# A change to a kernel

A Trainium2 kernel in raw Bass for eight cores. Each change is traced through the code before it is run; then its result is given, and at the end why.

## The inputs

From the reference program:

~~~python
kernel_name = 'mk_seq_preln_d1_jaxref_2048_329c16'
~~~

The reference program's inputs, by name, type and shape, before any split over the cores:

~~~text
L0_attn_hidden_states: float32 [4, 2048, 2048]
L0_attn_in_proj_w: float32 [5152, 2048]
L0_attn_conv_w: float32 [3072, 4]
L0_attn_conv_b: float32 [3072]
L0_attn_dt_bias: float32 [32]
L0_attn_A_log: float32 [32]
L0_attn_D: float32 [32]
L0_attn_ssm_norm_w: float32 [2048]
L0_attn_out_proj_w: float32 [2048, 2048]
L0_attn_input_ln_w: float32 [2048]
L0_attn_post_ln_w: float32 [2048]
L0_attn_gate_w: float32 [8192, 2048]
L0_attn_up_w: float32 [8192, 2048]
L0_attn_down_w: float32 [2048, 8192]
L0_ffn_w_gate: float32 [8192, 2048]
L0_ffn_w_up: float32 [8192, 2048]
L0_ffn_w_down: float32 [2048, 8192]
~~~

## The kernel

This version passes the check below. Parts that the changes do not touch are left out, as marked.

~~~python
import numpy as np
import concourse.bass as bass
import concourse.mybir as mybir
from concourse.bass_utils import run_bass_kernel_spmd
from concourse.alu_op_type import AluOpType as OP
F32 = mybir.dt.float32
BF16 = mybir.dt.bfloat16
I32 = mybir.dt.int32
I16 = mybir.dt.int16
AF = mybir.ActivationFunctionType
AX = mybir.AxisListType
D = 2048
T = 1024
# ... lines 14 to 31 left out
ROT = [[] for _ in range(112)]
# ... lines 33 to 37 left out
INPUTS = (
    ("xT", [D, TN]), ("xprevT", [D, TN]), ("winT", [41, 128, 2048]),
    ("woutT", [16, 128, 2048]), ("wgT", [64, 128, 2048]),
    ("wuT", [64, 128, 2048]), ("wdT", [16, 128, 8192]),
# ... lines 42 to 63 left out
PLACES = (
# ... lines 65 to 79 left out
    ("xt7", 164, 128, 2048, F32), ("xt8", 172, 128, 2048, F32),
    ("sq0", 124, 128, 512, F32), ("sq1", 126, 128, 512, F32),
    ("rscr", 128, 32, T, F32), ("rdtv", 132, 32, T, F32),
    ("rL", 136, 32, T, F32), ("rwl", 140, 32, T, F32),
    ("wxp", 144, 128, 2048, BF16), ("xb", 148, 128, 8 * T, BF16),
    ("wr0", 164, 128, 2048, BF16), ("wr1", 168, 128, 2048, BF16),
    ("wr2", 172, 128, 2048, BF16), ("wr3", 176, 128, 2048, BF16),
    ("rg0", 180, 128, 1028, BF16), ("rg1", 182.0625, 128, 1028, BF16),
    ("rg2", 184.125, 128, 1028, BF16), ("expL", 186.25, 96, T, F32),
    ("H", 190.25, 128, 1024, F32), ("lnt0", 194.25, 128, 512, F32),
    ("lnt1", 196.25, 128, 512, F32), ("ddiag", 198.25, 128, 2048, BF16),
    ("zeros32", 202.25, 32, Q, F32), ("xtp1", 124, 128, 1024, BF16),
    ("cs", 32, 128, 16 * T, BF16), ("P", 64, 128, 128, F32),
    ("bsw", 68, 128, 4 * T, BF16), ("lfl", 76, 24, 32 * Q, BF16),
    ("cc", 84, 128, 16 * T, BF16), ("ya", 116, 128, 16 * T, BF16),
    ("L3", 116, 32, 3 * T, BF16), ("wl2", 144, 32, 2 * T, BF16),
    ("pexp", 126, 64, 128, F32), ("selblk", 76, 96, 2048, F32),
    ("xtb1", 180, 128, 1024, BF16), ("wl3", 182, 96, T, BF16),
    ("onesel", 184, 24, 1024, BF16),
    ("e0", 186.25, 128, 512, BF16), ("e1", 187.25, 128, 512, BF16),
    ("gt0", 188.25, 128, 512, BF16), ("gt1", 189.25, 128, 512, BF16),
    ("Hb0", 194.25, 128, 1024, BF16), ("Hb1", 196.25, 128, 1024, BF16),
    ("wxt0", 0, 128, 2048, BF16), ("wxt1", 4, 128, 2048, BF16),
    ("tmpH", 8, 128, 512, F32), ("sqr0", 10, 128, 512, F32), ("sqr1", 12, 128, 512, F32),
    ("wo4", 148, 128, 2048, BF16), ("wo5", 152, 128, 2048, BF16),
    ("wo6", 156, 128, 2048, BF16), ("wo7", 160, 128, 2048, BF16),
# ... lines 106 to 112 stand in the diff
    ("wd1", 37, 128, 2048, BF16), ("wd2", 41, 128, 2048, BF16),
    ("wd3", 45, 128, 2048, BF16), ("g4", 113, 128, 16 * T, BF16),
    ("wg0", 181, 128, 2048, BF16), ("wu0", 185, 128, 2048, BF16),
    ("wg1", 189, 128, 2048, BF16), ("wu1", 177, 128, 2048, BF16),
# ... lines 117 to 122 stand in the diff
    ("p5t0", 191, 128, 512, F32), ("p5t1", 193, 128, 512, F32),
    ("xqt0", 44, 128, 512, F32), ("xqt1", 46, 128, 512, F32),
    ("run0", 195, 128, 512, F32), ("run1", 197, 128, 512, F32),
    ("dg1", 199, 128, 512, F32), ("scbc0", 201, 128, 512, F32),
    ("part0", 36, 128, 512, F32), ("part1", 38, 128, 512, F32),
    ("scbc1", 40, 128, 512, F32), ("cols", 48, 128, 128, F32),
    ("tqg0", 32, 128, 2048, BF16), ("tqu0", 36, 128, 2048, BF16),
    ("tqg1", 40, 128, 2048, BF16), ("tqu1", 44, 128, 2048, BF16),
    ("wt0", 177, 128, 1024, F32), ("wt1", 181, 128, 1024, F32),
    ("wt2", 185, 128, 1024, F32), ("wt3", 189, 128, 1024, F32),
    ("utmp", 193, 128, 512, F32),
    ("stg0", 195, 128, T, BF16), ("stg1", 197, 128, T, BF16),
    ("gsbc0", 201, 128, 512, F32), ("gsbc1", 199, 128, 512, F32),
    ("z8", 49, 128, 64 * T, BF16),
    ("td", 0, 128, 16 * 1024, BF16),
    ("maxc", 32, 128, 128, F32),
    ("qt0", 36, 128, 512, I16), ("qt1", 37, 128, 512, I16),
    ("dg2", 38, 128, 512, F32),
    ("zbc0", 40, 128, 512, F32), ("zbc1", 42, 128, 512, F32),
    ("ebc0", 44, 128, 512, F32), ("ebc1", 46, 128, 512, F32),
    ("fdw0", 177, 128, 1024, F32), ("fdw1", 181, 128, 1024, F32),
    ("fdw2", 185, 128, 1024, F32), ("fdw3", 189, 128, 1024, F32),
        ("h2t0", 197, 128, 512, F32), ("h2t1", 199, 128, 512, F32),
    ("tmp7", 201, 128, 512, F32),
)
GROUPS = ([("dt" if k < 0 else "xb", k, 0, n) for n in range(2) for k in range(-1, 8)]
# ... lines 149 to 152 left out
FIRST = {}
# ... lines 154 to 158 left out
OUT = [x for m in range(22) for x in ((m, 0), (m - 6, 1)) if 0 <= x[0] < 16]
# ... lines 160 to 167 left out
class Prog:
    def __init__(self):
# ... lines 170 to 175 left out
        self.pb = [nc.alloc_psum_tensor(f"pb{i}", [128, 512], F32) for i in range(8)]
# ... lines 177 to 179 left out
        for n, _, s in CAST_CONSTS:
# ... lines 181 to 184 left out
        b["hal"] = nc.alloc_sbuf_tensor("c_hal", [128, 48], BF16)
        b["tail"] = nc.alloc_sbuf_tensor("c_tail", [128, 24], BF16)
        b["le"] = nc.alloc_sbuf_tensor("c_le", [32, 8], F32)
        b["abc3"] = nc.alloc_sbuf_tensor("c_abc3", [128, 16], F32)
        b["onesm"] = nc.alloc_sbuf_tensor("c_onesm", [128, 128], F32)
        base = (nc.sbuf_base + 63) // 64 * 64
        for n, kb, p, c, dt in PLACES:
            b[n] = nc.alloc_sbuf_tensor_at(n, [p, c], dt, offset=base + int(kb * KB))
        self.b = {n: t[:] for n, t in b.items()}
        self.sems = {}
    def s(self, name):
        if name not in self.sems:
            self.sems[name] = self.nc.alloc_semaphore(name)
        return self.sems[name]
    def bar(self, e, c):
        e.drain().then_inc(self.s("stage"), 1)
        e.wait_ge(self.s("stage"), 5 * c.up("stage"))
    def sync_program(self, e):
        b, h, s, c = self.b, self.h, self.s, Count()
        for n, _, _ in CONSTS:
            e.dma_start(out=b[n], in_=h[n]).then_inc(s("const_ld"), 16)
        e.wait_ge(s("const_ld"), 16 * len(CONSTS))
        self.bar(e, c)
        self.sync_mixer(e)
        e.wait_ge(s("rs_norm4"), 32)
# ... lines 210 to 215 stand in the diff
        for j in range(64, 384):
            self.sync_mean(e, j)
        for m in range(16):
            e.wait_ge(s("dn_ev"), 96 + 2 * (m + 1))
            e.dma_start(out=h["sch2"][m * 128:(m + 1) * 128, :], in_=b["r2a"][:, m * T:(m + 1) * T]).then_inc(s("h2_st"), 16)
        e.wait_ge(s("gu_mm"), 128)
        for i in range(256):
            m, q = divmod(i, 4)
            if i == 3:
                e.wait_ge(s("p5_nrm"), 32)
            if i >= 4:
                e.wait_ge(s("q_w"), i - 3)
            e.dma_start(out=b[f"wt{i % 4}"], in_=h["fgT" if q < 2 else "fuT"][m, :, (q % 2) * 1024:(q % 2 + 1) * 1024]).then_inc(s(f"tw_ld{i % 4}"), 16)
        io = self.down_io()
        for i in range(8 * len(VISITS)):
            m, q = VISITS[i // 8][0], i % 8
            if i < 4:
                e.wait_ge(s("q_w"), 253 + i)
            else:
                e.wait_ge(s("q_td"), i - 3)
            e.dma_start(out=b[f"fdw{i % 4}"], in_=h["fdT"][m, :, q * 1024:(q + 1) * 1024]).then_inc(s(f"tw_ld{i % 4}"), 16)
            if i == 4:
                e.wait_ge(s("z_st1"), 16 * 64)
                e.wait_ge(s("ev_g"), 128)
                self.sync_h2(e, 0)
# ... lines 241 to 261 left out
    def sync_h2(self, e, g):
        m, n0 = self.group(g)
        e.dma_start(out=self.b[f"h2t{g % 2}"], in_=self.h["sch2"][m * 128:(m + 1) * 128, n0:n0 + 512]).then_inc(self.s(f"h2_ld{g % 2}"), 16)
    def sync_down(self, e, x):
        s = self.s
        _, kind, g = x
# ... lines 268 to 270 left out
        else:
            m, n0 = self.group(g)
            e.wait_ge(s("d_out"), g + 1)
            e.dma_start(out=self.h["outT"][m * 128:(m + 1) * 128, n0:n0 + 512], in_=self.b[f"h2t{g % 2}"]).then_inc(s(f"out_st{g % 2}"), 16)
# ... lines 275 to 283 left out
    def sync_mixer(self, e):
        b, h, s = self.b, self.h, self.s
        for q in range(16):
# ... lines 287 to 289 left out
            elif q == 13:
                e.wait_ge(s("x_nrm"), 32)
            elif q == 15:
# ... lines 293 to 306 left out
            for k in range(3):
                e.dma_start(out=b["lfl"][3 * i + k:3 * i + k + 1, :].rearrange("p (h q) -> p h q", h=32),
                            in_=b["L3"][0:32, k * T + i * Q:k * T + i * Q + Q]).then_inc(s("lfl_ld"), 16)
        e.wait_ge(s("cv_out"), len(UNITS))
        for par in range(2):
            e.dma_start(out=b["bsw"][64 * par:64 * par + 64, :],
                        in_=b["xb"][64 - 64 * par:128 - 64 * par, 4 * T:8 * T]).then_inc(s("bsw_ld"), 16)
        e.wait_ge(s("wl_sp"), 3)
        for k in range(2):
            e.dma_start(out=b["wl3"][32 + 32 * k:64 + 32 * k, :], in_=b["wl2"][0:32, k * T:(k + 1) * T]).then_inc(s("wl3_ld"), 16)
        e.wait_ge(s("sc_y"), 64)
        for i, (m, n) in enumerate(OUT):
            if i >= 3:
                e.wait_ge(s("op_ev"), i - 2)
            e.dma_start(out=b[f"lnl{i % 3}"], in_=h["scln"][m * 128:(m + 1) * 128, 512 * n:512 * n + 512]).then_inc(s(f"lnl_ld{i % 3}"), 16)
    def sync_ln_store(self, e, i):
        n, m = divmod(i, 16)
        e.wait_ge(self.s("ln_rd"), i + 1)
        e.dma_start(out=self.h["scln"][m * 128:(m + 1) * 128, 512 * n:512 * n + 512],
                    in_=self.b[f"lnt{i % 2}"]).then_inc(self.s(f"ln_st{i % 2}"), 16)
    def gpsimd_program(self, e):
        b, h, s, c = self.b, self.h, self.s, Count()
        for n, src, _ in CAST_CONSTS + CAST_PLACED:
            e.dma_start(out=b[n], in_=h[src]).then_inc(s("const_ldg"), 16)
        e.wait_ge(s("const_ldg"), 16 * len(CAST_CONSTS + CAST_PLACED))
        self.bar(e, c)
# ... lines 333 to 350 stand in the diff
            for par in range(2):
# ... lines 352 to 357 stand in the diff
        e.dma_start(out=b["wdt"].rearrange("p (j c) -> p j c", j=16),
                    in_=h["winT"][40].rearrange("p (j c) -> p j c", j=16)[:, :, 0:32]).then_inc(s("wres_a"), 16)
        for k in range(8):
            e.dma_start(out=b["wres"][:, k * 2048:(k + 1) * 2048], in_=h["winT"][16 + k]).then_inc(s("wres_a" if k < 3 else "wres_b"), 16)
        for i in range(32):
            n, m = divmod(i, 16)
            if m == 0:
                e.wait_ge(s("st_rr"), 3 + n)
            e.wait_ge(s("x_sub"), 32 + i + 1)
            if i >= 2:
                e.wait_ge(s(f"ln_st{i % 2}"), 16 * (i // 2))
            q = 8 + i // 4
            e.tensor_tensor(b[f"lnt{i % 2}"], b[f"xt{XT[q]}"][:, (m % 4) * 512:(m % 4 + 1) * 512], b["rr"],
                            OP.mult).then_inc(s("ln_rd"), 1)
        e.wait_ge(s("ln_rd"), 32)
        e.wait_ge(s("x_nrm"), 64)
        for k in range(4):
            self.gpsimd_ring(e, k)
        e.wait_ge(s("rw_L"), 2)
        e.wait_ge(s("rw_w"), 2)
        e.wait_ge(s("x_nrm"), 64)
        self.gpsimd_split(e, b["rL"], [b["L3"][:, k * T:(k + 1) * T] for k in range(3)], "L3_sp")
        for k in range(4, 20):
            self.gpsimd_ring(e, k)
        e.wait_ge(s("cv_out"), len(UNITS))
        e.dma_start(out=b["onesel"], in_=h["onesel"]).then_inc(s("osel_ld"), 16)
        self.gpsimd_split(e, b["rwl"], [b["wl3"][0:32, :]] + [b["wl2"][:, k * T:(k + 1) * T] for k in range(2)], "wl_sp")
        for k in range(20, 36):
            self.gpsimd_ring(e, k)
        e.wait_ge(s("wT_cp"), 2)
        e.wait_ge(s("ip_mm"), len(GROUPS))
        for i in range(NCH - 1):
            e.wait_ge(s("xt_cp"), 9 + i)
            if i >= 2:
                e.wait_ge(s("sc_st"), 2 * (i - 1))
            self.weighted(e, f"xtb{i % 2}", i, f"wxt{i % 2}").then_inc(s("sc_wx"), 1)
        for j in range(16):
            self.gpsimd_ssm(e, 0, j)
        e.wait_ge(s("sc_ymm"), 64)
        for k in range(36, 40):
# ... lines 398 to 405 stand in the diff
        return f"wo{(k - 32) % 8}"
    def gpsimd_ring(self, e, k):
        s = self.s
        if 4 <= k < 36:
            p = k - 4
            e.wait_ge(s("ip_mm"), FIRST[("c", p, 1, 1)] + 1 if p < 16 else FIRST[("z", p - 16, 1, 1)] + 1)
        if k >= 40:
            e.wait_ge(s("op_mm"), OUT.index((k - 40, 1)) + 1)
        src = self.h["winT"][24 + k if k < 16 else k - 16] if k < 32 else self.h["woutT"][k - 32]
        e.dma_start(out=self.b[self.ring(k)], in_=src).then_inc(s(f"{self.ring(k)}_ld"), 16)
    def gpsimd_split(self, e, src, parts, done):
        b, s = self.b, self.s
        for k, p in enumerate(parts):
            e.tensor_copy(p, src).then_inc(s(done), 1)
            e.drain()
            if k < 2:
# ... lines 422 to 427 stand in the diff
        y = b["ya"][:, j * T + 512 * n:j * T + 512 * n + 512]
        e.tensor_scalar(y, y, b["ssmw"][:, j:j + 1], None, OP.mult).then_inc(s("y_sc"), 1)
    def tensor_program(self, e):
        b, s, c, pb = self.b, self.s, Count(), self.pb
        self.bar(e, c)
        self.tensor_mixer(e)
        for qt in range(4):
            for m in range(16):
                e.wait_ge(s(f"gu_ld{m % 2}"), 32 * (8 * qt + m // 2 + 1))
                for ni, (n0, nsz) in enumerate(HALVES):
                    g = 32 * qt + 2 * m + ni
                    if g < 2:
                        e.wait_ge(s("rs_norm4"), 16 * (ni + 1))
                    else:
                        e.wait_ge(s("gu_ev"), g - 1)
                    for p, w in ((0, "wg"), (1, "wu")):
                        for j in range(16):
                            i = e.matmul(pb[p + 4 * ni][:, 0:512], b[f"{w}{m % 2}"][:, j * 128:(j + 1) * 128],
                                         b["rms2"][:, j * T + n0:j * T + n0 + 512], start=(j == 0), stop=(j == 15))
                    i.then_inc(s("gu_mm"), 1)
            for m in range(16):
                e.wait_ge(s(f"wd_ld{m % 4}"), 16 * (4 * qt + m // 4 + 1))
                for ni, (n0, nsz) in enumerate(HALVES):
                    g = 32 * qt + 2 * m + ni
                    if g >= 2:
                        e.wait_ge(s("dn_ev"), g - 1)
                    for j in range(16):
                        if m == 0:
                            e.wait_ge(s("gu_ev"), 32 * qt + 2 * j + ni + 1)
# ... lines 457 to 465 stand in the diff
            e.wait_ge(s(f"z_st{par}"), 16 * 64)
        for k in range(64):
            self.tensor_h64max(e, k, 0)
        self.tensor_tokrow(e, c, "dg2")
        self.tensor_tokrow(e, c, "dg2")
        for k in range(4):
            self.tensor_h64(e, 64 + k, 0)
        g = 0
        for v, (m, ns) in enumerate(VISITS):
            for n in ns:
                if g >= 2:
                    e.wait_ge(s("d_ps"), g - 1)
                if n:
                    e.wait_ge(s("zq"), 128)
                for j in range(64):
                    if j % 8 == 0:
                        e.wait_ge(s("q_td"), 8 * v + j // 8 + 1)
                    if v == 0:
                        if j < 60:
                            self.tensor_h64(e, 68 + j, 0)
                        e.wait_ge(s("zq"), j + 1)
                    p = (8 * v + j // 8) % 16
                    i = e.matmul(pb[4 + g % 2][:, 0:512], b["td"][:, p * 1024 + (j % 8) * 128:p * 1024 + (j % 8) * 128 + 128],
                                 b["z8"][:, j * T + n * 512:j * T + n * 512 + 512], start=(j == 0), stop=(j == 63))
                    if j % 8 == 7 and n == ns[-1]:
                        i.then_inc(s("t_d"), 1)
                    elif j == 63:
                        i.then_inc(s("d_mm"), 1)
                    if 1 <= v < EARLY and j % 4 == 3:
                        for kind, u in ROT[16 * (v - 1) + j // 4]:
                            if kind == "max":
                                self.tensor_h64max(e, 128 + u, 512)
                            elif kind == "quant":
                                self.tensor_h64(e, 192 + u, 512)
                            else:
                                self.tensor_tokrow(e, c, "dg2")
                g += 1
        self.bar(e, c)
# ... lines 504 to 517 stand in the diff
        for ni, (n0, nsz) in enumerate(HALVES):
            e.wait_ge(s("p5_nrm"), 16 * (ni + 1))
            for ip in range(16):
                g = 16 * ni + ip
                if g == 0:
                    e.wait_ge(s("l5_rd"), 1)
                if g >= 4:
                    e.wait_ge(s("h1_cp"), g - 3)
                for j, k in enumerate(sorted(range(16), key=lambda k: -H16[ip, k])):
                    o = 0 if H16[ip, k] > 0 else 128
                    i = e.matmul(pb[g % 4][:, 0:512], b["h128pm"][:, o:o + 128],
                                 b["ln2"][:, k * T + n0:k * T + n0 + 512], start=(j == 0), stop=(j == 15))
                i.then_inc(s("h1_mm"), 1)
                if g == 2:
                    self.tensor_means(e)
                if g == 17:
                    self.tensor_tokmax(e, c, "run0", "h1_max", 4)
                if g == 18:
                    self.tensor_tokrow(e, c, "dg1")
                if g == 20:
                    self.tensor_tokrow(e, c, "dg1")
    def tensor_tokmax(self, e, c, run, ready, n):
        s = self.s
        e.wait_ge(s(ready), n)
        if c.at("tk_row"):
            e.wait_ge(s("tk_cp"), c.at("tk_row"))
# ... lines 544 to 547 left out
    def tensor_tokrow(self, e, c, diag):
# ... lines 549 to 553 left out
        e.matmul(self.pb[6][:, 0:512], self.b["onesm"], self.b[diag][:, 0:512], start=True, stop=True).then_inc(s("tk_row"), 1)
    def tensor_gu6(self, e, c):
        b, s, pb = self.b, self.s, self.pb
        for m in range(65):
            if m < 64:
                for ni, (n0, nsz) in enumerate(HALVES):
                    for wi, tq in enumerate(("tqg", "tqu")):
# ... lines 561 to 574 left out
                        for j in range(16):
                            i = e.matmul(pb[wi + 2 * ni][:, 0:512], b[f"{tq}{m % 2}"][:, j * 128:(j + 1) * 128],
                                         b["xq"][:, j * T + n0:j * T + n0 + 512], start=(j == 0), stop=(j == 15))
# ... lines 578 to 582 left out
    def tensor_h128(self, e, m):
        b, s, pb = self.b, self.s, self.pb
        for ni, (n0, nsz) in enumerate(HALVES):
# ... lines 586 to 588 left out
            e.matmul(pb[4 + ni][:, 0:512], b["h128pm"][:, 0:128], b[f"stg{m % 2}"][:, n0:n0 + 512],
                     start=True, stop=True).then_inc(s("h128_mm"), 1)
    def tensor_h64(self, e, u, n0):
        b, s, pb = self.b, self.s, self.pb
        k = u % 64
        self.tensor_h64bank(e, u)
        e.matmul(pb[u % 4][:, 0:512], b["h64d"], b["z8"][:, k * T + n0:k * T + n0 + 512],
                 start=True, stop=True).then_inc(s("h64_mm"), 1)
    def tensor_h64max(self, e, u, n0):
        b, s, pb = self.b, self.s, self.pb
        tb, q = divmod(u % 64, 16)
        self.tensor_h64bank(e, u)
        for k in range(4):
            o = (4 * q + k) * T + n0 + tb * 128
# ... lines 603 to 609 left out
        b, s, pb = self.b, self.s, self.pb
# ... lines 611 to 642 left out
    def tensor_sums(self, e, hn, m0, m1):
        b, s, pb = self.b, self.s, self.pb
# ... lines 645 to 647 left out
        for m in range(m0, m1):
# ... lines 649 to 651 left out
            e.matmul(pb[pa][:, 0:512], b["onesm"], b[f"xt{XT[q]}"][:, (m % 4) * 512:(m % 4 + 1) * 512],
                     start=(m == 0), stop=(m == 15))
            e.wait_ge(s("x_sq"), i + 1)
            e.matmul(pb[pq][:, 0:512], b["onesm"], b[f"sq{i % 2}"], start=(m == 0), stop=(m == 15)).then_inc(s("st_mm"), 1)
    def tensor_groups(self, e, g0, g1):
        b, s, pb = self.b, self.s, self.pb
        for g in range(g0, g1):
# ... lines 659 to 670 left out
            for j in range(16):
# ... lines 672 to 674 left out
                elif kind == "xb":
# ... lines 676 to 701 left out
        b, s, pb = self.b, self.s, self.pb
# ... lines 703 to 712 left out
    def tensor_cscale(self, e, k):
# ... lines 714 to 717 left out
        elif k == 0:
# ... lines 719 to 723 left out
    def tensor_scan(self, e):
        b, s, pb = self.b, self.s, self.pb
        last = len(GROUPS)
        e.wait_ge(s("ip_ev"), last - 2)
# ... lines 728 to 736 left out
        self.tensor_groups(e, last - 2, last - 1)
        self.tensor_bc(e, 0)
        self.tensor_groups(e, last - 1, last)
# ... lines 740 to 758 left out
        b, s, pb = self.b, self.s, self.pb
# ... lines 760 to 773 left out
        b, s, pb = self.b, self.s, self.pb
# ... lines 775 to 788 left out
    def tensor_y(self, e, i, g):
        b, s, pb = self.b, self.s, self.pb
# ... lines 791 to 794 left out
        elif k == 0:
# ... lines 796 to 823 left out
                             b[f"wxt{i % 2}"][:, g * 256 + par * 128:g * 256 + par * 128 + 128], start=True, stop=True)
        x.then_inc(s("sc_st"), 1)
    def tensor_rs(self, e, j):
        s = self.s
        e.wait_ge(s("rs_sq"), j + 1)
        if j == 16:
            e.wait_ge(s("rs_sd"), 1)
        e.matmul(self.pb[6][:, 0:512], self.b["onesm"], self.b[f"sqr{j % 2}"], start=(j % 16 == 0),
                 stop=(j % 16 == 15)).then_inc(s("rs_mm"), 1)
    def tensor_outproj(self, e):
        b, s, pb = self.b, self.s, self.pb
        e.wait_ge(s("sc_y"), 64)
        rs = 16
        for g, (m, n) in enumerate(OUT):
            if g >= 3:
                e.wait_ge(s("op_ev"), g - 2)
            if n == 0:
                w = self.ring(32 + m)
                e.wait_ge(s(f"{w}_ld"), 16 * (9 + m // 8 if w[:2] == "wr" else m // 8 + 1))
            e.wait_ge(s("y_sc"), 16 * (n + 1))
            w = self.ring(32 + m)
            for j in range(16):
                i = e.matmul(pb[g % 3][:, 0:512], b[w][:, j * 128:(j + 1) * 128],
                             b["ya"][:, j * T + 512 * n:j * T + 512 * n + 512], start=(j == 0), stop=(j == 15))
            i.then_inc(s("op_mm"), 1)
            for _ in range(4):
# ... lines 850 to 864 stand in the diff
        e.memset(b["zeros32"], 0.0)
        e.memset(b["onesb"], 1.0)
        e.memset(b["onesm"], 1.0)
        e.memset(b["magic"][:, 0:1], MAGIC)
        e.memset(b["magic"][:, 1:2], -MAGIC)
        e.memset(b["magic"][:, 2:3], EPS)
        e.memset(b["magic"][:, 3:4], EPS * EPS)
        self.bar(e, c)
        e.wait_ge(s("aexp"), 1)
        e.tensor_single_scalar(b["aexp"], b["aexp"], -1.0, OP.mult)
        self.vector_mixer(e)
        for qt in range(4):
            for m in range(16):
                for ni, (n0, nsz) in enumerate(HALVES):
                    g = 32 * qt + 2 * m + ni
                    e.wait_ge(s("gu_silu"), g + 1)
                    if qt and m == 0:
                        e.wait_ge(s("dn_mm"), 32 * qt)
                    e.tensor_tensor(b["g4"][:, m * T + n0:m * T + n0 + 512], b[f"stile{ni}"], pb[1 + 4 * ni][:, 0:512], OP.mult).then_inc(s("gu_ev"), 1)
                if qt == 0:
                    e.wait_ge(s(f"p4_ld{m % 2}"), 16 * (m // 2 + 1))
                    r2 = b["r2a"][:, m * T:(m + 1) * T]
                    e.tensor_tensor(r2, r2, b[f"p3x{m % 2}"], OP.add).then_inc(s("p4_add"), 1)
            for m in range(16):
                for ni, (n0, nsz) in enumerate(HALVES):
                    e.wait_ge(s("dn_mm"), 32 * qt + 2 * m + ni + 1)
                    r2 = b["r2a"][:, m * T + n0:m * T + n0 + 512]
                    e.tensor_tensor(r2, r2, pb[2 + ni][:, 0:512], OP.add).then_inc(s("dn_ev"), 1)
# ... lines 893 to 920 left out
    def vector_rot(self, e, c, w):
        b = self.b
        for kind, u in ROT[w]:
            if kind == "max":
                self.vector_zmax(e, 1, u)
            elif kind == "quant":
                self.vector_zpr(e, 1, u)
        if w == 48:
            self.vector_diag(e, "dg2", self.vector_zscale(e, c, 1)[0])
        if w == 51:
            self.vector_tokrow(e, c, b["zbc1"])
            self.vector_diag(e, "dg2", b["cols"][:, 52:56])
        if w == 53:
            self.vector_tokrow(e, c, b["ebc1"])
    def vector_means(self, e):
        b, s, abc = self.b, self.s, self.b["abc3"]
        e.wait_ge(s("p0_act"), 384)
        for w in range(3):
            src = b["p0colA"][:, 128 * w:128 * w + 128] if w < 2 else b["p0colB"]
            i = e.reduce_sum(b["p0tot"][:, w:w + 1], src, axis=AX.X)
        i.then_inc(s("p0_tot"), 1)
        e.wait_ge(s("p0_sum"), 1)
        e.tensor_scalar(abc[:, 6:9], self.pb[6][:, 0:3], float(np.float32(1.0 / (8192.0 * 2048.0))), EPS, OP.mult, OP.max)
        e.drain()
        e.tensor_single_scalar(abc[:, 0:3], abc[:, 6:9], 0.5, OP.mult)
        e.tensor_single_scalar(abc[:, 3:6], abc[:, 6:9], -0.5, OP.mult)
        e.tensor_single_scalar(abc[:, 9:10], abc[:, 8:9], -1.0, OP.mult)
        e.reciprocal(abc[:, 10:11], abc[:, 8:9])
        e.reciprocal(abc[:, 12:14], abc[:, 6:8])
# ... lines 950 to 956 stand in the diff
            e.drain()
            e.tensor_tensor(sq, mean, mean, OP.mult)
            e.drain()
            x = e.scalar_tensor_tensor(rstd, pb[ni][:, 0:512], 1.0 / 2048.0, sq, OP.mult, OP.subtract)
            x.then_inc(s("l5_var"), 1)
        e.drain().then_inc(s("l5_rd"), 1)
        for ni in range(2):
            e.wait_ge(s("l5_sd"), ni + 1)
            e.reciprocal(b["rb"][:, ni * 512:ni * 512 + 512], b["rb"][:, ni * 512:ni * 512 + 512])
            e.drain()
            if ni == 0:
                for m in range(16):
                    self.vector_ln2(e, 0, m)
                self.vector_means(e)
    def vector_ln2(self, e, ni, m):
        b, n0 = self.b, 512 * ni
        e.tensor_tensor(b[f"p5t{m % 2}"], b["r2a"][:, m * T + n0:m * T + n0 + 512], b["mb"][:, n0:n0 + 512], OP.subtract)
        e.drain()
        e.tensor_tensor(b["ln2"][:, m * T + n0:m * T + n0 + 512], b[f"p5t{m % 2}"], b["rb"][:, n0:n0 + 512],
                        OP.mult).then_inc(self.s("p5_nrm"), 1)
    def vector_rot1(self, e, c):
        b, s = self.b, self.s
        for ip in range(16):
            self.vector_ln2(e, 1, ip)
            if ip % 4 == 3:
# ... lines 982 to 1004 left out
        ni, q = divmod(g, 4)
# ... lines 1006 to 1042 left out
    def vector_tokrow(self, e, c, dst):
        s = self.s
        e.wait_ge(s("tk_row"), c.up("tk_row"))
        e.tensor_copy(dst, self.pb[6][:, 0:512]).then_inc(s("tk_cp"), 1)
        e.drain()
    def vector_xq(self, e, ni, k):
# ... lines 1049 to 1052 left out
        e.tensor_scalar(b["xq"][:, o:o + 512], tmp, MAGIC, MAGIC, OP.add, OP.subtract).then_inc(self.s("xq_q"), 1)
# ... lines 1054 to 1118 left out
    def vector_zpr(self, e, ni, k):
# ... lines 1120 to 1125 left out
        e.tensor_tensor(b[f"qt{a % 2}"], self.pb[u % 4][:, 0:512], b[f"zbc{ni}"], OP.mult).then_inc(s("z_pr"), 1)
# ... lines 1127 to 1133 left out
    def vector_down(self, e, v, last):
        b, s = self.b, self.s
        ns = VISITS[v][1]
        n = ns[last]
        g = sum(len(x[1]) for x in VISITS[:v]) + (len(ns) - 1 if last else 0)
        if last:
            e.wait_ge(s("t_d"), 8 * (v + 1))
        else:
            e.wait_ge(s("d_mm"), sum(len(x[1]) - 1 for x in VISITS[:v]) + 1)
# ... lines 1143 to 1145 left out
        e.tensor_tensor(b[f"h2t{g % 2}"], b["tmp7"], b[f"h2t{g % 2}"], OP.add).then_inc(s("d_out"), 1)
        e.drain()
    def vector_mixer(self, e):
        b, s, pb = self.b, self.s, self.pb
# ... lines 1150 to 1209 left out
        b, s, pb = self.b, self.s, self.pb
# ... lines 1211 to 1241 left out
    def vector_conv(self, e, u):
# ... lines 1243 to 1245 left out
        last = FIRST[("xb" if k < 8 else "c", k if k < 8 else k - 8, half, n if half == 0 else 1)]
        e.wait_ge(s("ip_ev"), last + 1)
        if half == 0 and n == 0:
            e.memset(rg[:, 0:3], 0.0)
        elif k < 8:
# ... lines 1251 to 1256 left out
        e.tensor_scalar(acc, rg[:, 0:W], w[:, 0:1], b["convb"][:, k:k + 1], OP.mult, OP.add)
        for t in (1, 2, 3):
            e.drain()
            x = e.scalar_tensor_tensor(acc, rg[:, t:t + W], w[:, t:t + 1], acc, OP.mult, OP.add)
        x.then_inc(s("cv_acc"), 1)
    def vector_rows(self, e, half):
# ... lines 1263 to 1267 left out
        e.scalar_tensor_tensor(dtv, scr, 0.0, wl, OP.max, OP.add)
# ... lines 1269 to 1273 left out
        for i in range(NCH):
            x = e.tensor_tensor_scan(L[:, i * Q:(i + 1) * Q], scr[:, i * Q:(i + 1) * Q], b["zeros32"], 0.0, OP.add, OP.add)
# ... lines 1276 to 1278 left out
        if half == 0:
            e.tensor_copy(le.rearrange("p (i q) -> p i q", q=1), L3[:, :, Q - 1:Q])
            for i in range(6, -1, -1):
                e.drain()
                e.tensor_tensor(le[:, i:i + 1], le[:, i:i + 1], le[:, i + 1:i + 2], OP.add)
# ... lines 1284 to 1303 left out
        b, s, pb = self.b, self.s, self.pb
# ... lines 1305 to 1324 left out
    def vector_state(self, e, i, hf):
# ... lines 1326 to 1334 left out
        e.tensor_tensor(H, b["tmpH"], self.pb[7][:, 0:512], OP.add).then_inc(s("sc_h"), 1)
        e.drain()
    def vector_outproj(self, e):
        b, s, pb = self.b, self.s, self.pb
        e.wait_ge(s("rs_sd"), 1)
        e.reciprocal(b["rbc0"], b["rbc0"])
        e.drain()
        n1, last0 = OUT.index((0, 1)), OUT.index((15, 0))
        for g, (m, n) in enumerate(OUT):
            if g == n1:
                e.wait_ge(s("rs_sd"), 2)
                e.reciprocal(b["rbc1"], b["rbc1"])
                e.drain()
            e.wait_ge(s("op_mm"), g + 1)
            tmp = b[f"tmpo{g % 2}"]
            e.tensor_tensor(tmp, pb[g % 3][:, 0:512], b[f"rbc{n}"], OP.mult)
            e.drain()
            e.wait_ge(s(f"lnl_ld{g % 3}"), 16 * (g // 3 + 1))
            e.tensor_tensor(b["r2a"][:, m * T + 512 * n:m * T + 512 * n + 512], tmp, b[f"lnl{g % 3}"], OP.add).then_inc(s("op_ev"), 1)
            k = g - last0 - 4
            if 0 <= k < 4:
                self.vector_rms2(e, 0, 4 * k, 4 * k + 4)
        self.vector_rms2(e, 1, 0, 16)
    def vector_rms2(self, e, n, m0, m1):
        b, s = self.b, self.s
        if m0 == 0:
            e.wait_ge(s("r2_sd"), n + 1)
            e.reciprocal(b[f"rb2{n}"], b[f"rb2{n}"])
            e.drain()
        for m in range(m0, m1):
            o = m * T + 512 * n
            e.scalar_tensor_tensor(b["rms2"][:, o:o + 512], b["r2a"][:, o:o + 512], b["wpost"][:, m:m + 1], b[f"rb2{n}"],
                                   OP.mult, OP.mult).then_inc(s("rs_norm4"), 1)
    def scalar_program(self, e):
        b, h, s, c, pb = self.b, self.h, self.s, Count(), self.pb
        e.wait_ge(s("const_ld"), 16 * len(CONSTS))
        e.activation(b["aexp"], b["alog"], AF.Exp).then_inc(s("aexp"), 1)
        self.bar(e, c)
        self.scalar_mixer(e)
        for qt in range(4):
            for k in range(32):
                g, ni = 32 * qt + k, k % 2
                e.wait_ge(s("gu_mm"), g + 1)
                if g >= 2:
                    e.wait_ge(s("gu_ev"), g - 1)
                e.activation(b[f"stile{ni}"], pb[4 * ni][:, 0:512], AF.Silu).then_inc(s("gu_silu"), 1)
                self.scalar_mean(e, 48 * qt + k)
            if qt < 3:
                for k in range(32, 48):
                    self.scalar_mean(e, 48 * qt + k)
# ... lines 1385 to 1391 stand in the diff
            e.wait_ge(s("l5_var"), ni + 1)
            rb = b["rb"][:, ni * 512:ni * 512 + 512]
            e.activation(rb, rb, AF.Sqrt, bias=b["magic"][:, 2:3]).then_inc(s("l5_sd"), 1)
        for g in range(32):
            e.wait_ge(s("h1_mm"), g + 1)
            o = (g % 16) * T + 512 * (g // 16)
            e.activation(b["Y1"][:, o:o + 512], pb[g % 4][:, 0:512], AF.Identity).then_inc(s("h1_cp"), 1)
            if g in (20, 22, 24, 26):
                self.scalar_round6(e, (g - 20) // 2)
        for m in range(64):
            if m + 1 < 64:
                self.scalar_round6(e, 4 * m + 4)
            self.scalar_silu6(e, m, 0)
            if m + 1 < 64:
                self.scalar_round6(e, 4 * m + 5)
            if m:
                self.scalar_rot128(e, m - 1)
            if m + 1 < 64:
                self.scalar_round6(e, 4 * m + 6)
            self.scalar_silu6(e, m, 1)
            if m + 1 < 64:
                self.scalar_round6(e, 4 * m + 7)
        self.scalar_rot128(e, 63)
        self.scalar_td(e, 0)
        self.scalar_td(e, 1)
        for k in range(64):
# ... lines 1418 to 1437 left out
    def scalar_zq(self, e, a):
# ... lines 1439 to 1441 left out
        e.activation(b["z8"][:, o:o + 512], b[f"qt{a % 2}"], AF.Identity).then_inc(s("zq"), 1)
# ... lines 1443 to 1462 left out
        for ni in range(2):
            e.wait_ge(s("h128_mm"), 2 * m + ni + 1)
            e.activation(stg[:, ni * 512:ni * 512 + 512], self.pb[4 + ni][:, 0:512], AF.Identity).then_inc(s("h128_ev"), 1)
    def scalar_mixer(self, e):
        b, s, pb = self.b, self.s, self.pb
# ... lines 1468 to 1483 left out
        self.scalar_sd(e, 3)
        for i in range(NCH):
            if i >= 2:
                e.wait_ge(s("prev_mm"), i - 1)
            self.scalar_turn(e, "xtb0" if i % 2 == 0 else "xtp1", i)
            if i % 2:
                self.scalar_groups(e, 18 + i // 2, 19 + i // 2)
        zg = FIRST[("z", 0, 1, 0)]
        for g in range(22, zg):
            self.scalar_groups(e, g, g + 1)
            if g == 22:
                self.scalar_rows(e, 1)
            if g == 27:
                self.scalar_rowse(e, 1)
            if g == 29:
                e.wait_ge(s("H0"), 1)
                e.wait_ge(s("ln_st0"), 16 * 16)
                e.activation(b["Hb0"], b["H"], AF.Identity).then_inc(s("Hb_cp"), 1)
        self.scalar_conv(e, len(UNITS) - 1)
        e.wait_ge(s("lfl_ld"), 16 * 24)
        self.scalar_groups(e, zg, len(GROUPS) - 2)
        self.scalar_scan(e)
        e.wait_ge(s("rs_mm"), 16)
        self.scalar_rms(e, pb[6], "rbc0").then_inc(s("rs_sd"), 1)
        for j in range(16, 32):
# ... lines 1509 to 1523 stand in the diff
        e.wait_ge(s("st_rd"), hn + 1)
        e.activation(b["rrho"], b["var"], AF.Sqrt, scale=1.0 + EPS, bias=b["magic"][:, 3:4])
        if hn == 3:
            e.wait_ge(s("ln_rd"), 16)
        if hn >= 2:
            e.activation(b["rr"], b["var"], AF.Sqrt, bias=b["magic"][:, 2:3])
        e.drain().then_inc(s("st_sd"), 1)
    def scalar_rms(self, e, ps, dst):
        b = self.b
        return e.activation(b[dst], ps[:, 0:512], AF.Sqrt, scale=1.0 / 2048.0, bias=b["magic"][:, 2:3])
    def scalar_squares(self, e, hn, m0, m1):
        b, s = self.b, self.s
        for m in range(m0, m1):
            i = 16 * hn + m
            q = i // 4
            e.wait_ge(s(f"in_ld{XT[q]}"), 16 * XLD[q])
            if i >= 2:
                e.wait_ge(s("st_mm"), i - 1)
            e.activation(b[f"sq{i % 2}"], b[f"xt{XT[q]}"][:, (m % 4) * 512:(m % 4 + 1) * 512], AF.Square).then_inc(s("x_sq"), 1)
    def scalar_groups(self, e, g0, g1, hn=0):
        b, s, pb = self.b, self.s, self.pb
        for g in range(g0, g1):
            kind, k, half, n = GROUPS[g]
            e.wait_ge(s("ip_mm"), g + 1)
            ps = pb[self.bank(g)]
# ... lines 1549 to 1552 left out
            elif kind == "z":
# ... lines 1554 to 1573 left out
            elif kind in ("xb", "c") and u == 16 and n == 1:
# ... lines 1575 to 1577 left out
    def scalar_conv(self, e, u):
# ... lines 1579 to 1586 left out
        dst = b["xb"][:, k * T:(k + 1) * T] if k < 8 else b["cc"][:, (k - 8) * T:(k - 7) * T]
        if half == 0:
            dst = dst[:, 512 * n:512 * n + 512]
        e.activation(dst, b[f"acc{u % 2}"][:, 0:W], AF.Silu).then_inc(s("cv_out"), 1)
# ... lines 1591 to 1616 left out
        b, s, pb = self.b, self.s, self.pb
# ... lines 1618 to 1640 left out
    def scalar_rs(self, e, j):
# ... lines 1642 to 1646 left out
        e.activation(b[f"sqr{j % 2}"], b["ya"][:, blk * T + 512 * n:blk * T + 512 * n + 512], AF.Square).then_inc(s("rs_sq"), 1)
# ... lines 1648 to 1661 left out
def _host_prepare(inputs):
# ... lines 1663 to 1666 left out
    consts = {
        "winT": _tile_w(winp),
        "woutT": _tile_w(np.asarray(inputs["L0_attn_out_proj_w"], f32)),
        "wgT": _tile_w(np.asarray(inputs["L0_attn_gate_w"], f32)),
        "wuT": _tile_w(np.asarray(inputs["L0_attn_up_w"], f32)),
# ... lines 1672 to 1754 left out
~~~

## The check

Each version is built for the chip and then run in the instruction-level simulator with its race detector on. The run must end, and the outputs must be finite and agree with the reference within bounds. A version can fail by a data race, a semaphore race, a deadlock, NaN or inf, wrong values, a read of memory that it has not written, or a refusal by the build. The simulator fills memory that was never written with NaN and refuses most reads of bytes that still belong to an earlier tile. The race detector takes semaphore waits and drains, with what follows from them, as order. Queue order serves between TensorE's matmuls and transposes, except in the row-tile case below; on another engine it does not order a compute instruction's write after an earlier compute instruction's read, whatever the distance. It also counts as data races, when nothing orders them, two engines on one PSUM bank and 32-partition quadrant, reads included; two matmuls from different row tiles of one tiling mode into one bank and quadrant; and two Pool instructions in which different Q7 cores both read or both write the same 16 partitions, the cores being counted from each operand's start partition. A wait on an engine's compute instruction covers its earlier compute instructions. Most reads of SBUF or PSUM bytes last written under another tensor's name are refused, padding included.

## Change 1, to the kernel above

~~~diff
--- before.py
+++ after.py
@@ -106,7 +106,8 @@
     ("lnl0", 32, 128, 512, F32), ("lnl1", 34, 128, 512, F32), ("lnl2", 36, 128, 512, F32),
     ("tmpo0", 38, 128, 512, F32), ("tmpo1", 40, 128, 512, F32),
     ("s2q0", 42, 128, 512, F32), ("s2q1", 44, 128, 512, F32),
-    ("rbc1", 46, 128, 512, F32), ("rbc0", 113, 128, 512, F32),
+    ("s2q2", 144, 128, 512, F32), ("s2q3", 146, 128, 512, F32),
+    ("rbc1", 46, 128, 512, F32), ("r2q0", 199, 128, 512, F32), ("r2q1", 201, 128, 512, F32), ("rbc0", 113, 128, 512, F32),
     ("rb20", 195, 128, 512, F32), ("rb21", 197, 128, 512, F32),
     ("r2a", 49, 128, 16 * T, F32),
     ("rms2", 0, 128, 16 * T, BF16), ("wd0", 33, 128, 2048, BF16),
@@ -117,6 +118,7 @@
     ("p3x0", 145, 128, T, F32), ("p3x1", 149, 128, T, F32),
     ("stile0", 193, 128, 512, BF16), ("stile1", 194, 128, 512, BF16),
     ("l5sq0", 0, 128, T, F32), ("l5sq1", 4, 128, T, F32),
+    ("l5ax", 8, 128, T, F32), ("l5aq", 12, 128, T, F32),
     ("ln2", 0, 128, 16 * T, BF16), ("xq", 0, 128, 16 * T, BF16),
     ("mb", 40, 128, T, F32), ("rb", 44, 128, T, F32),
     ("Y1", 113, 128, 16 * T, F32),
@@ -210,6 +212,8 @@
         for m in range(16):
             if m >= 2:
                 e.wait_ge(s("p4_add"), m - 1)
+            elif m == 0:
+                e.wait_ge(s("r2_mm"), 6)
             e.dma_start(out=b[f"p3x{m % 2}"], in_=h["xT"][m * 128:(m + 1) * 128, 3:TN]).then_inc(s(f"p4_ld{m % 2}"), 16)
             for j in range(4 * m, 4 * m + 4):
                 self.sync_mean(e, j)
@@ -333,18 +337,17 @@
         self.gpsimd_mixer(e)
         for qt in range(4):
             for m in range(16):
-                i = 16 * qt + m
-                if m >= 2 or qt:
-                    e.wait_ge(s("gu_mm"), 2 * (i - 1))
-                elif m == 1:
-                    e.wait_ge(s("op_mm"), 32)
-                e.dma_start(out=b[f"wg{i % 2}"], in_=h["wgT"][i]).then_inc(s(f"gu_ld{i % 2}"), 16)
-                e.dma_start(out=b[f"wu{i % 2}"], in_=h["wuT"][i]).then_inc(s(f"gu_ld{i % 2}"), 16)
+                if m or qt:
+                    self.gpsimd_gu(e, 16 * qt + m)
             for m in range(16):
                 i = 16 * qt + m
                 if i >= 4:
                     e.wait_ge(s("dn_mm"), 2 * (i - 3))
                 e.dma_start(out=b[f"wd{i % 4}"], in_=h["wdT"][m, :, qt * 2048:(qt + 1) * 2048]).then_inc(s(f"wd_ld{i % 4}"), 16)
+                if qt == 3 and m >= 5:
+                    self.gpsimd_sums5(e, m - 4)
+        self.gpsimd_sums5(e, 12)
+        self.gpsimd_sums5(e, 13)
         e.wait_ge(s("h2_st"), 256)
         for m in range(64):
             e.wait_ge(s("h128_ev"), 2 * m + 2)
@@ -352,6 +355,22 @@
                 e.dma_start(out=b["z8"][64 * par + m:64 * par + m + 1, :].rearrange("p (j t) -> p j t", j=64),
                             in_=b[f"stg{m % 2}"][par:128:2, :]).then_inc(s(f"z_st{m % 2}"), 16)
         self.bar(e, c)
+    def gpsimd_gu(self, e, i):
+        b, h, s = self.b, self.h, self.s
+        if i >= 2:
+            e.wait_ge(s("gu_mm"), 2 * (i - 1))
+        elif i == 1:
+            e.wait_ge(s("op_mm"), 32)
+        e.dma_start(out=b[f"wg{i % 2}"], in_=h["wgT"][i]).then_inc(s(f"gu_ld{i % 2}"), 16)
+        e.dma_start(out=b[f"wu{i % 2}"], in_=h["wuT"][i]).then_inc(s(f"gu_ld{i % 2}"), 16)
+    def gpsimd_sums5(self, e, m):
+        b, s = self.b, self.s
+        e.wait_ge(s("dn_ev"), 96 + 2 * (m + 1))
+        e.wait_ge(s("l5_sq"), m + 1)
+        x0, q0 = (b["r2a"][:, 0:T], b["l5sq0"]) if m == 1 else (b["l5ax"], b["l5aq"])
+        e.drain()
+        e.tensor_tensor(b["l5ax"], x0, b["r2a"][:, m * T:(m + 1) * T], OP.add)
+        e.tensor_tensor(b["l5aq"], q0, b[f"l5sq{m % 2}"], OP.add).then_inc(s("l5_ac"), 1)
     def gpsimd_mixer(self, e):
         b, h, s = self.b, self.h, self.s
         e.wait_ge(s("in_ld3"), 16)
@@ -398,8 +417,16 @@
             self.gpsimd_ring(e, k)
         for j in range(16):
             self.gpsimd_ssm(e, 1, j)
-        for k in range(40, 48):
-            self.gpsimd_ring(e, k)
+        for g in range(len(OUT) + 3):
+            if g < len(OUT) and OUT[g][1] and OUT[g][0] < 8:
+                self.gpsimd_ring(e, 40 + OUT[g][0])
+            if g == OUT.index((9, 1)):
+                self.gpsimd_gu(e, 0)
+            if g >= 3 and 1 <= OUT[g - 3][0] < 14:
+                m, n = OUT[g - 3]
+                e.wait_ge(s("r2_sq"), g - 2)
+                e.drain()
+                e.tensor_tensor(b[f"r2q{n}"], b[f"r2q{n}"], b[f"s2q{self.squared(g - 3) % 4}"], OP.add).then_inc(s("r2_ac"), 1)
     def ring(self, k):
         if k < 32 or (k - 32) % 8 < 4:
             return f"wr{k % 4}"
@@ -422,6 +449,8 @@
                 e.tensor_tensor(b["rscr"], src, p, OP.subtract)
                 e.drain()
                 src = b["rscr"]
+    def squared(self, g):
+        return sum(m > 0 for m, _ in OUT[:g])
     def gpsimd_ssm(self, e, n, j):
         b, s = self.b, self.s
         e.wait_ge(s("rs_sq"), 16 * n + j + 1)
@@ -457,9 +486,11 @@
                         i = e.matmul(pb[2 + ni][:, 0:512], b[f"wd{m % 4}"][:, j * 128:(j + 1) * 128],
                                      b["g4"][:, j * T + n0:j * T + n0 + 512], start=(j == 0), stop=(j == 15))
                     i.then_inc(s("dn_mm"), 1)
-                if qt == 3 and m:
-                    self.tensor_stats5(e, m - 1)
-        self.tensor_stats5(e, 15)
+        e.wait_ge(s("l5_ac"), 13)
+        self.tensor_stats5(e, b["l5ax"], b["l5aq"], True, False)
+        for m in (14, 15):
+            e.wait_ge(s("l5_sq"), m + 1)
+            self.tensor_stats5(e, b["r2a"][:, m * T:(m + 1) * T], b[f"l5sq{m % 2}"], False, m == 15)
         self.tensor_rot1(e, c)
         self.tensor_gu6(e, c)
         for par in range(2):
@@ -504,14 +535,11 @@
     def tensor_means(self, e):
         e.wait_ge(self.s("p0_tot"), 1)
         e.matmul(self.pb[6][:, 0:3], self.b["onesm"], self.b["p0tot"], start=True, stop=True).then_inc(self.s("p0_sum"), 1)
-    def tensor_stats5(self, e, m):
-        b, s, pb = self.b, self.s, self.pb
-        e.wait_ge(s("l5_sq"), m + 1)
+    def tensor_stats5(self, e, x, q, first, last):
+        b, s, pb = self.b, self.s, self.pb
         for ni, (n0, nsz) in enumerate(HALVES):
-            e.matmul(pb[4 + ni][:, 0:512], b["onesm"], b["r2a"][:, m * T + n0:m * T + n0 + 512],
-                     start=(m == 0), stop=(m == 15))
-            i = e.matmul(pb[ni][:, 0:512], b["onesm"], b[f"l5sq{m % 2}"][:, n0:n0 + 512],
-                         start=(m == 0), stop=(m == 15))
+            e.matmul(pb[4 + ni][:, 0:512], b["onesm"], x[:, n0:n0 + 512], start=first, stop=last)
+            i = e.matmul(pb[ni][:, 0:512], b["onesm"], q[:, n0:n0 + 512], start=first, stop=last)
         i.then_inc(s("l5_mm"), 1)
     def tensor_rot1(self, e, c):
         b, s, pb = self.b, self.s, self.pb
@@ -850,15 +878,23 @@
                 if rs < 32:
                     self.tensor_rs(e, rs)
                     rs += 1
-            if g >= 4:
-                self.tensor_rs2(e, g - 4)
-        for g in range(28, 32):
-            self.tensor_rs2(e, g)
-    def tensor_rs2(self, e, g):
+            if g == OUT.index((15, 0)) + 1:
+                self.tensor_rs2(e, 0, 0)
+                self.tensor_rs2(e, 0, 14)
+            if g == OUT.index((15, 0)) + 2:
+                self.tensor_rs2(e, 0, 15)
+        for m in (0, 14, 15):
+            self.tensor_rs2(e, 1, m)
+    def tensor_rs2(self, e, n, m):
         s = self.s
-        m, n = OUT[g]
-        e.wait_ge(s("r2_sq"), g + 1)
-        e.matmul(self.pb[3 + n][:, 0:512], self.b["onesm"], self.b[f"s2q{g % 2}"], start=(m == 0),
+        if m == 0:
+            e.wait_ge(s("r2_ac"), sum(1 <= x < 14 for x, _ in OUT[:OUT.index((13, n)) + 1]))
+            q = f"r2q{n}"
+        else:
+            g = OUT.index((m, n))
+            e.wait_ge(s("r2_sq"), g + 1)
+            q = f"s2q{self.squared(g) % 4}"
+        e.matmul(self.pb[3 + n][:, 0:512], self.b["onesm"], self.b[q], start=(m == 0),
                  stop=(m == 15)).then_inc(s("r2_mm"), 1)
     def vector_program(self, e):
         b, s, c, pb = self.b, self.s, Count(), self.pb
@@ -950,7 +986,7 @@
         e.drain().then_inc(s("abc_rd"), 1)
     def vector_norm2(self, e):
         b, s, pb = self.b, self.s, self.pb
-        e.wait_ge(s("l5_mm"), 16)
+        e.wait_ge(s("l5_mm"), 3)
         for ni, (n0, nsz) in enumerate(HALVES):
             mean, rstd, sq = b["mb"][:, n0:n0 + 512], b["rb"][:, n0:n0 + 512], b[f"p5t{ni}"]
             e.tensor_single_scalar(mean, pb[4 + ni][:, 0:512], 1.0 / 2048.0, OP.mult)
@@ -1385,7 +1421,7 @@
         for m in range(16):
             e.wait_ge(s("dn_ev"), 96 + 2 * (m + 1))
             if m >= 2:
-                e.wait_ge(s("l5_mm"), m - 1)
+                e.wait_ge(s("l5_ac"), max(m - 2, 1))
             e.activation(b[f"l5sq{m % 2}"], b["r2a"][:, m * T:(m + 1) * T], AF.Square).then_inc(s("l5_sq"), 1)
             self.scalar_mean(e, 176 + m)
         for ni in range(2):
@@ -1509,15 +1545,23 @@
             self.scalar_rs(e, j)
         e.wait_ge(s("rs_mm"), 32)
         self.scalar_rms(e, pb[6], "rbc1").then_inc(s("rs_sd"), 1)
+        free = [("r2_ac", 0)] * 4
+        ac = 0
         for g, (m, n) in enumerate(OUT):
             e.wait_ge(s("op_ev"), g + 1)
-            if g >= 2:
-                e.wait_ge(s("r2_mm"), g - 1)
-            e.activation(b[f"s2q{g % 2}"], b["r2a"][:, m * T + 512 * n:m * T + 512 * n + 512], AF.Square).then_inc(s("r2_sq"), 1)
+            dst = f"r2q{n}"
+            if m:
+                k = self.squared(g) % 4
+                dst = f"s2q{k}"
+                if free[k][1]:
+                    e.wait_ge(s(free[k][0]), free[k][1])
+                ac += m < 14
+                free[k] = ("r2_ac", ac) if m < 14 else ("r2_mm", 3 * n + m - 12)
+            e.activation(b[dst], b["r2a"][:, m * T + 512 * n:m * T + 512 * n + 512], AF.Square).then_inc(s("r2_sq"), 1)
             if g == OUT.index((15, 0)) + 2:
-                e.wait_ge(s("r2_mm"), g - 1)
+                e.wait_ge(s("r2_mm"), 3)
                 self.scalar_rms(e, pb[3], "rb20").then_inc(s("r2_sd"), 1)
-        e.wait_ge(s("r2_mm"), 32)
+        e.wait_ge(s("r2_mm"), 6)
         self.scalar_rms(e, pb[4], "rb21").then_inc(s("r2_sd"), 1)
     def scalar_sd(self, e, hn):
         b, s = self.b, self.s
~~~

### Trace

1. The hunks in order.
 - PLACES adds `s2q2` (144–146 KB), `s2q3` (146–148), `r2q0` (199–201), `r2q1` (201–203), `l5ax` (8–12) and `l5aq` (12–16).
 - Sync adds a wait `r2_mm` ≥ 6 before the first `p3x0` load.
 - GpSimd's gate/up loads move into `gpsimd_gu`, and `gpsimd_sums5` adds up 14 blocks and increments `l5_ac`.
 - GpSimd's out-projection loop now mixes rings 40–47, `gpsimd_gu(0)` and adds into `r2q{n}` (`r2_ac`); `squared` gives the slot.
 - Tensor's `tensor_stats5` runs three times on banks 4, 5, 0, 1. `tensor_rs2` runs six times on banks 3 and 4.
 - Vector waits `l5_mm` ≥ 3.
 - Scalar waits `l5_ac`, and rotates four `s2q` slots through `free`.

2. OUT by hand: (0,0)…(5,0) are indices 0–5. Then (6,0) is 6, (0,1) is 7, (7,0) is 8, and so on up to (15,0) at 24, (9,1) at 25 and (10,1)…(15,1) at 26–31. `squared(g)` is g−1 for g = 1..7 and g−2 from 8. So slot 2 is first written at index 3 and slot 3 at index 4.

3. Does the `l5sq` rotation hold? After `gpsimd_sums5(m)`, `l5_ac` is m.
 - Scalar at m=2 overwrites block 0, read by sums5(1), and waits 1. At m=3 it overwrites block 1, also read by sums5(1), and waits 1.
 - At m=8 it waits 6; at m=15 it overwrites block 13 and waits 13.
 - Blocks 14 and 15 go to TensorE and are not overwritten there.
 The line `max(m - 2, 1)` closes it.

4. Is the GpSimd accumulation ordered with itself? Each pair is preceded by `e.drain()`; the two adds write different buffers. All operands are fp32 in SBUF from partition 0, so cores share no partitions. Tensor's wait on `l5_ac` ≥ 13 covers the unmarked `l5ax` add as an earlier instruction. The sum holds 0..13, then 14 and 15: sixteen blocks, three `l5_mm` increments, matching the vector wait.

5. Are 8–16 KB free for `l5ax` and `l5aq`? They lie inside `rms2` (0–32). The first write waits `dn_ev` ≥ 100, which follows `dn_mm`, and that follows all gate/up matmuls on TensorE. `ln2` reuses the bytes only after `l5_mm` ≥ 3. Closed.

6. Can the fifth phase deadlock? sums5(1) is issued after the `wd` load for m=5 and needs only `dn_ev` 100 and `l5_sq` 2. Scalar m=2 needs `l5_ac` 1. sums5(13) comes after every `wd` load. No printed line closes a cycle.

7. Out-projection counts. `r2_mm` order is (0,0) 1, (0,14) 2, (0,15) 3, (1,0) 4, (1,14) 5, (1,15) 6. `3 * n + m - 12` gives 2, 3, 5, 6. Correct.
 - Index 5 reuses slot 0 of index 1 and waits `r2_ac` 1, raised at GpSimd's g=4.
 - Index 22, (14,0), reuses slot 0 of index 18, accumulated at g=21. Index 26 reuses slot 0 of index 22 and waits `r2_mm` 2, issued after tensor group 25.
 - Scalar then waits `r2_mm` 3, issued after group 26, whose `r2_sq` 25 is already done. Vector's g=28 needs `r2_sd` 1, raised after scalar index 26.
 - GpSimd's last add, j=29, comes at g=32, within 35 trips. No cycle shows.

8. Ring and gate loads: ring(40+m) is issued at g = index of (m,1) and waits `op_mm` g+1. `gpsimd_gu(0)` at g=25 follows ring(47)'s wait on `op_mm` 22; `wg0`/`wu0` (181–189) hold scan buffers used before `sc_y`, on which tensor waited. i=1 keeps `op_mm` ≥ 32. Closed.

9. `r2q0`/`r2q1` lie over `ddiag` (198.25–202.25) and `zeros32`. Scalar's first write waits `op_ev` ≥ 1, behind tensor's `sc_y` ≥ 64 and behind vector's earlier work. No out-projection line reads either. Closed on the printed lines.

10. Who owns 144–148 KB during the out-projection? `("ya", 116, 128, 16 * T, BF16)` takes 16 × 1024 × 2 = 32768 bytes per partition, so it spans 116–148 KB. Block j is 2 KB at 116 + 2j: block 14 is 144–146 and block 15 is 146–148. `s2q2` (512 × 4 = 2048 bytes) is exactly block 14, and `s2q3` exactly block 15.

11. Is `ya` dead by then? Every out-projection group reads it: `b["ya"][:, j * T + 512 * n:j * T + 512 * n + 512]` for j = 0..15, through group 31. Scalar writes `s2q2` at index 3 after `op_ev` ≥ 4 and `s2q3` at index 4 after `op_ev` ≥ 5. So blocks 14 and 15 are live.

12. Does any wait order the two? Before the write at index 3, scalar has waited `op_ev` 4, covering groups 0–3 only. Slot 2 has no prior user, so `free[2][1]` is 0 and no wait is emitted. Tensor group 4 waits `op_ev` ≥ 2, group 5 waits 3, and group 6 waits 4; the new r2 waits on TensorE start only after group 25. So the reads of block 14 in groups 4, 5 and 6 are unordered with the scalar write. An earlier read meets a later unordered write, or the reverse: either way it is a race.

13. The later consequence: whichever order time gives, subsequent groups read `ya` bytes last written under `s2q2`, which the check refuses; the products would also be wrong. The added sync wait on `r2_mm` ≥ 6 protects only `p3x0` (145–149), not `ya`.

14. Which comes first? Scalar enters the loop after `rs_mm` ≥ 32, whose last increment follows tensor group 3, then does a Sqrt and four squares. Group 4 starts after that same increment, so its reads of block 14 and the write to `s2q2` fall near each other, unordered on every schedule. If the write lands first, the stale-name refusal could surface at the same read.

15. Weighing: the counts, slots and waits of the new pipeline hold. The fault is the placement of `s2q2`/`s2q3` over live `ya` blocks 14 and 15. The forecast is a data race between ScalarE's Square write and TensorE's out-projection read, with the stale-name read as second candidate and wrong values behind it.

Verdict before the run: it fails with a data race (chance of passing: 3 in 100).

### Result

The version read memory that it had not written, or went out of bounds.

~~~text
RuntimeError: Attempt to read data for sbuf tensor ya_102 (id: 90) accessed memory that's potentially conflicting with
  - s2q2_132 (line 194, 
~~~

## Trying a fix

Step 13's second candidate is what shows: the cut message has `ya_102` (id: 90) read over bytes of `s2q2_132`. Steps 10 and 11 give the placement. Both slots need bytes idle until `op_mm` 32; 189–193, under `wg1`, qualify if its load also waits for Pool's adds.

~~~diff
--- before.py
+++ after.py
@@ -107,5 +107,5 @@
     ("tmpo0", 38, 128, 512, F32), ("tmpo1", 40, 128, 512, F32),
     ("s2q0", 42, 128, 512, F32), ("s2q1", 44, 128, 512, F32),
-    ("s2q2", 144, 128, 512, F32), ("s2q3", 146, 128, 512, F32),
+    ("s2q2", 189, 128, 512, F32), ("s2q3", 191, 128, 512, F32),
     ("rbc1", 46, 128, 512, F32), ("r2q0", 199, 128, 512, F32), ("r2q1", 201, 128, 512, F32), ("rbc0", 113, 128, 512, F32),
     ("rb20", 195, 128, 512, F32), ("rb21", 197, 128, 512, F32),
@@ -362,4 +362,5 @@
         elif i == 1:
             e.wait_ge(s("op_mm"), 32)
+            e.wait_ge(s("r2_ac"), 26)
         e.dma_start(out=b[f"wg{i % 2}"], in_=h["wgT"][i]).then_inc(s(f"gu_ld{i % 2}"), 16)
         e.dma_start(out=b[f"wu{i % 2}"], in_=h["wuT"][i]).then_inc(s(f"gu_ld{i % 2}"), 16)
~~~

The slots leave `ya`. `op_mm` 32 covers TensorE's read of slot 2 for (15, 0), and `r2_ac` 26, thirteen adds per half, covers Pool's reads before `wg1` lands. The new bytes lie over `expL`, `gt1` and `H`; `op_ev` 4 likely follows their last uses, though the scan's readers are left out. A left-out placement or a second fault hidden by the early stop is the remaining risk, moderate against settled counts. Chance of passing: 82 in 100.

The patched version passed the check.

The pass confirms that the slots are clear of `ya`; it was not run on a chip. The patch cures the fault and keeps the four-slot rotation. It gives up issuing the `wg1` load before Pool's adds end; no run tested that wait alone. The `r2_mm` ≥ 6 wait is spare, as it was in change 1, being implied by `rs_norm4` ≥ 32. "Step 13's second candidate" is step 15's. The forecast guessed at left-out scan readers, and `gt0` overlaps too, at 189–189.25.

## Why change 1 failed

By the check's text, most reads of bytes last written under another tensor's name are refused. Before the change the squares went only to `s2q0` and `s2q1`, at 42–46 KB, which overlap no `ya` byte, so TensorE's reads needed no order against them. The cut message does not name the reading instruction: it may be an `op_mm` matmul, or Pool's `gpsimd_ssm` on the second half of `ya`, which nothing printed orders against these writes either.

A chip would be harmed: squares would replace projection inputs in the same SBUF bytes, giving wrong output (not run).

The trace in hindsight. Steps 10 and 11 found the real cause. Step 15 went wrong in ranking the outcomes: it put the unordered pair first and the stale-name read second.

A race does exist: nothing printed orders the first `s2q2` write with the reads of block 14 in groups 4 to 9. But later groups are bound to read after the write. Group 10 waits for the load of `ring(40)`, which GpSimd issues only after waiting `r2_sq` ≥ 4, so groups 10 to 31 read block 14 after the write. The refusal is raised at the read itself. Nothing printed says that the detector reports before such a read; step 15 assumed it, although the last sentence of step 14 admits that the refusal could surface at the same read.

The counts and slots of step 7 hold, and the patched version passes with them unchanged.

To carry over. When a new scratch buffer is placed at a fixed offset, compute the byte span of every buffer still read in that phase.
